# A change to a kernel

A Trainium2 kernel in Tile. Each change is traced through the code before it is run; then its result is given, and at the end why.

## The inputs

From the reference program:

~~~python
kernel_name = 'mk_seq_postln_d2_jaxref_r4_7ae0bc'
~~~

The reference program's inputs, by name, type and shape:

~~~text
L0_attn_x: float32 [2, 1024, 512]
L0_attn_cos: float32 [1024, 32]
L0_attn_sin: float32 [1024, 32]
L0_attn_Wq: float32 [512, 512]
L0_attn_Wk: float32 [512, 512]
L0_attn_Wv: float32 [512, 512]
L0_attn_Wo: float32 [512, 512]
L0_ffn_gate_up_packed: int32 [2816, 64]
L0_ffn_gate_up_scales: float16 [4, 2816]
L0_ffn_down_packed: int32 [512, 176]
L0_ffn_down_scales: float16 [11, 512]
L1_attn_Wq: float32 [32, 512]
L1_attn_Wk: float32 [32, 512]
L1_attn_Wog: float32 [512, 512]
L1_attn_Wig: float32 [512, 512]
L1_attn_Wo: float32 [512, 512]
L1_attn_g_norm_w: float32 [512]
L1_ffn_router_weight: float32 [512]
L1_ffn_router_bias: float32 [1]
L1_ffn_w1: float32 [512, 2048]
L1_ffn_b1: float32 [2048]
L1_ffn_w2: float32 [2048, 512]
L1_ffn_b2: float32 [512]
~~~

## The kernel

This version passes the check below. Lines that stand in the diff are not repeated here, as marked.

~~~python
from contextlib import ExitStack
import numpy as np
import concourse.bass as bass
import concourse.tile as tile
from concourse import mybir
from concourse._compat import with_exitstack
F32 = mybir.dt.float32
F32R = mybir.dt.float32r
F16 = mybir.dt.float16
BF16 = mybir.dt.bfloat16
I32 = mybir.dt.int32
AF = mybir.ActivationFunctionType
ALU = mybir.AluOpType
AX = mybir.AxisListType
PSUM = bass.MemoryType.PSUM
DRAM = bass.MemoryType.DRAM
P = 128
B, T, C = 2, 1024, 512
NB = 4
KC = C // P
I_FF = 1408
NI = I_FF // P
DFF = 2048
NF = DFF // P
TOPK = 512
ROW = C + 4
CH = 64
FG = 2 * NI
CODE = -(1 << 31) + 0x0E000000
UNIT = 2.0**14
def _constants():
    t = np.arange(P)
    tt, ii = t[:, None], t[None, :]
    same = (tt // CH) == (ii // CH)
    mid = (ii // CH) * CH + CH // 2 - 1
    e1 = np.where(same & (tt > mid) & (tt <= ii), 1.0, 0.0)
    e1 -= np.where(same & (tt > ii) & (tt <= mid), 1.0, 0.0)
    e2 = np.where(ii < CH, (tt > ii) & (tt < CH), (tt >= CH) & (tt <= ii)) * 1.0
    e3 = (tt <= ii) * 1.0
    parts = {
        "ident": np.eye(P),
        "cm": -np.concatenate([e1, -e1, e2, e3], axis=1),
        "suf": -1.0 * (tt > ii),
        "caus": same & (tt <= ii),
        "tril": ii < tt,
# ... lines 46 to 54 stand in the diff
        at[name] = (n, a.shape[1])
        n += a.shape[1]
    table = np.concatenate([np.asarray(a, np.float32) for a in parts.values()], axis=1)
    shift = (28 - 4 * (t % 8)).astype(np.int32)[:, None]
    return table, at, shift
_TABLE, _AT, _SHIFT = _constants()
@with_exitstack
def body(ctx: ExitStack, tc: tile.TileContext, a: dict, out: bass.AP):
    nc = tc.nc
    cpool = ctx.enter_context(tc.tile_pool(name="const", bufs=1))
    xpool = ctx.enter_context(tc.tile_pool(name="x", bufs=1))
    xtp = ctx.enter_context(tc.tile_pool(name="xT", bufs=3))
    wpool = ctx.enter_context(tc.tile_pool(name="w", bufs=1))
    sp = ctx.enter_context(tc.tile_pool(name="small", bufs=3))
    pmm = ctx.enter_context(tc.tile_pool(name="pmm", bufs=4, space=PSUM))
    pacc = ctx.enter_context(tc.tile_pool(name="pacc", bufs=4, space=PSUM))
    dram = ctx.enter_context(tc.tile_pool(name="dram", bufs=1, space=DRAM))
    def mm_bank(name):
        return pmm.tile([P, 512], F32, tag="mm", name=name)
    def acc_bank(name):
        return pacc.tile([P, 512], F32, tag="acc", name=name)
    table = cpool.tile([P, _TABLE.shape[1]], F32, name="table")
    nc.scalar.dma_start(out=table, in_=a["table"])
    def const(name):
# ... lines 79 to 86 stand in the diff
        nc.gpsimd.tensor_copy(
            x_row[blk][:, :, C:], const("place")[:, 4 * blk : 4 * blk + 4].unsqueeze(2).to_broadcast([P, 4, ROW - C])
        )
    def load_w(dst, name):
        nc.sync.dma_start(out=dst, in_=a[name].rearrange("(k p) o -> p k o", p=P))
    def load_xT(blk):
        t = xtp.tile([P, KC, 512], F32, tag="xT", name=f"x0T{blk}")
        nc.sync.dma_start(
            out=t, in_=a["xT"][:, blk * 512 : (blk + 1) * 512].rearrange("(k p) t -> p k t", p=P)
        )
        return t
    load_w(Wk, "WkT")
    xT = {0: load_xT(0)}
    load_w(Wv, "WvT")
    xT[1] = load_xT(1)
    load_w(Wq, "WqT")
    load_w(Wo, "WoT")
    for blk in range(NB):
        nc.scalar.dma_start(
            out=x_t[blk], in_=a["x"][blk * 512 : (blk + 1) * 512, :].rearrange("(c p) d -> p c d", p=P)
        )
    shift = cpool.tile([P, 1], I32, name="shift")
    nc.scalar.dma_start(out=shift, in_=a["shift"])
    gw = cpool.tile([P, KC], F32, name="gw")
    nc.scalar.dma_start(out=gw, in_=a["gw"])
    b1 = cpool.tile([P, NF], F32, name="b1")
    nc.scalar.dma_start(out=b1, in_=a["b1"])
    rw = cpool.tile([P, C], F32, name="rw")
    nc.scalar.dma_start(out=rw, in_=a["rw"].to_broadcast([P, C]))
    b2 = cpool.tile([P, C], F32, name="b2")
    nc.scalar.dma_start(out=b2, in_=a["b2"].to_broadcast([P, C]))
    rb = cpool.tile([P, 1], F32, name="rb")
    nc.scalar.dma_start(out=rb, in_=a["rb"].to_broadcast([P, 1]))
# ... lines 120 to 132 stand in the diff
        nc.vector.bn_aggr(mv, st)
    def transposed(x, name):
        pt = mm_bank(name)
        for k in range(KC):
            nc.tensor.transpose(pt[:, k * P : (k + 1) * P], x[:, k * P : (k + 1) * P], ident)
        return pt
    def transpose_block(blk, name):
        t = xtp.tile([P, KC, 512], F32, tag="xT", name=name)
        for i in range(4):
            pt = transposed(x_t[blk][:, i], f"{name}p")
            nc.scalar.copy(t[:, :, i * P : (i + 1) * P], pt.rearrange("p (k t) -> p k t", k=KC))
        return t
    def split_block(blk, name, pool):
        hi = xtp.tile([P, KC, 512], F32R, tag="xT", name=f"{name}h")
        lo = pool.tile([P, KC, 512], F32R, tag="lo", name=f"{name}l")
        for i in range(4):
            pt = transposed(x_t[blk][:, i], f"{name}p").rearrange("p (k t) -> p k t", k=KC)
            cut = slice(i * P, (i + 1) * P)
            nc.scalar.copy(hi[:, :, cut], pt)
            nc.vector.tensor_sub(lo[:, :, cut], pt, hi[:, :, cut].bitcast(F32))
        return hi, lo
    def project(ps, lhs, w, start=True, stop=True):
        for k in range(KC):
            nc.tensor.matmul(ps, lhs[:, k], w[:, k], start=start and k == 0, stop=stop and k == KC - 1)
    fp4 = ctx.enter_context(ExitStack())
    wfp4 = fp4.enter_context(tc.tile_pool(name="wfp4", bufs=1))
    wgu = wfp4.tile([P, KC, 2 * I_FF], F32R, name="wgu")
    wdn = wfp4.tile([P, NI, C], F32, name="wdn")
    gus = wfp4.tile([KC * FG, P], F16, name="gus")
    nc.scalar.dma_start(out=gus, in_=a["gus"].rearrange("k (f p) -> (k f) p", p=P))
    s1 = ctx.enter_context(ExitStack())
    wk = s1.enter_context(tc.tile_pool(name="s1", bufs=2))
    dq = s1.enter_context(tc.tile_pool(name="dq", bufs=2))
    def unpack(dst, packed, scales, n):
        pk = dq.tile([P, 704], I32, tag="pk", name="pk")[:, :n]
        src = bass.AP(packed.tensor, packed.offset, [packed.ap[0], (0, 8), packed.ap[1]])
        nc.sync.dma_start(out=pk, in_=src)
        nc.vector.tensor_scalar(pk, pk, shift, 3, ALU.logical_shift_left, ALU.arith_shift_right)
        nc.vector.tensor_scalar(pk, pk, CODE, None, ALU.bitwise_and)
        half = pk.bitcast(F16).rearrange("p (n two) -> p n two", two=2)[:, :, 1]
        if scales is None:
            nc.gpsimd.tensor_scalar(dst, half, UNIT, None, ALU.mult)
        else:
            sc = dq.tile([P, C], F16, tag="sc", name="sc")[:, :n]
            nc.sync.dma_start(out=sc, in_=scales.to_broadcast([P, n]))
            nc.vector.scalar_tensor_tensor(dst, half, UNIT, sc, ALU.mult, ALU.mult)
    def unpacking():
        n = 704
        for j in range(2 * I_FF // n):
            cut = slice(j * n, (j + 1) * n)
            for g in range(KC):
                yield wgu[:, g, cut], a["gu"][16 * g : 16 * (g + 1), cut], None, n
        for g in range(NI):
            yield wdn[:, g], a["dn"][16 * g : 16 * (g + 1), :], a["dns"][g : g + 1, :], C
    to_unpack = unpacking()
    def unpack_some(n):
        for _ in range(n):
            job = next(to_unpack, None)
            if job is not None:
                unpack(*job)
    def elu1(dst, ps):
        e = wk.tile([P, C], F32, tag="e", name="e")
        nc.vector.tensor_scalar_min(e, ps, 0.0)
        nc.scalar.activation(e, e, AF.Exp)
        nc.vector.scalar_tensor_tensor(dst, ps, 0.0, e, ALU.max, ALU.add)
    for b in range(B):
        kv = [acc_bank(f"kv{b}_{c}") for c in range(KC)]
        pending = None
        def add_kv(i, k, v):
            for c in range(KC):
                nc.tensor.matmul(
                    kv[c][:, : P + 1], k[:, c * P : (c + 1) * P], v[:, c], start=i == 0, stop=i == 7
                )
        for i in range(8):
            lhs = xT[2 * b + i // 4][:, :, (i % 4) * P : (i % 4 + 1) * P]
            kp, vp = mm_bank("kp"), mm_bank("vp")
            project(kp, lhs, Wk)
            project(vp, lhs, Wv)
            if pending is not None:
                add_kv(*pending)
            k = wk.tile([P, C], F32, tag="k", name="k")
            elu1(k, kp)
            v = wk.tile([P, KC, P + 1], F32, tag="v", name="v")
            nc.gpsimd.memset(v[:, :, P : P + 1], 1.0)
            nc.scalar.copy(v[:, :, :P], vp.rearrange("p (c e) -> p c e", c=KC))
            pending = (i, k, v)
            unpack_some(1)
        add_kv(*pending)
        kvm = wk.tile([P, KC, P + 4], F32, tag="kvm", name="kvm", bufs=1)
        heads = const("heads")
        for c in range(KC):
            nc.vector.tensor_mul(kvm[:, c, :P], kv[c][:, :P], heads[:, :P])
            nc.vector.tensor_scalar_mul(kvm[:, c, P:], heads[:, P:], kv[c][:, P : P + 1])
        for j in range(2):
            blk = 2 * b + j
            qT = []
            for c in range(KC):
                qp = mm_bank("qp")
                for k in range(KC):
                    nc.tensor.matmul(
                        qp, Wq[:, k, c * P : (c + 1) * P], xT[blk][:, k], start=k == 0, stop=k == KC - 1
                    )
                q = wk.tile([P, 512], F32, tag="q", name="q", bufs=4)
                elu1(q, qp)
                qT.append(q)
            if blk < 2:
                xT[blk + 2] = load_xT(blk + 2)
            mv = sp.tile([P, 4, 2], F32, tag="mv", name="mv")
            for i in range(4):
                oz = wk.tile([P, KC, 4, 32], F32, tag="oz", name="oz")
                for h in range(2):
                    num = mm_bank("num")[:, : 2 * (P + 4)].rearrange("p (c e) -> p c e", c=2)
                    for c in range(2):
                        nc.tensor.matmul(
                            num[:, c], qT[2 * h + c][:, i * P : (i + 1) * P], kvm[:, 2 * h + c], start=True, stop=True
                        )
                    z = sp.tile([P, 2, 4], F32, tag="z", name="z")
                    nc.vector.tensor_scalar_add(z, num[:, :, P:], 1e-6)
                    nc.vector.reciprocal(z, z)
                    nc.vector.tensor_mul(
                        oz[:, 2 * h : 2 * h + 2],
                        num[:, :, :P].rearrange("p c (h e) -> p c h e", h=4),
                        z.unsqueeze(3).to_broadcast([P, 2, 4, 32]),
                    )
                pt = transposed(oz.rearrange("p c h e -> p (c h e)"), "ozT")
                oT = wk.tile([P, KC, P], F32, tag="oT", name="oT")
                nc.scalar.copy(oT.rearrange("p k t -> p (k t)"), pt)
                ao = acc_bank("ao")
                project(ao, oT, Wo)
                x = x_t[blk][:, i]
                nc.vector.tensor_add(x, ao, x)
                row_stats(mv[:, i], x)
                unpack_some(1)
# ... lines 266 to 273 stand in the diff
        pg = mm_bank("pg")
        nc.tensor.transpose(pg[:, : KC * FG], sg, ident[: KC * FG, : KC * FG])
        scale = wk2.tile([P, KC * FG], F32, name="scale", bufs=1)
        nc.scalar.copy(scale, pg[:, : KC * FG])
        def scaled_sum(f, parts, name):
            acc = wk2.tile([P, 512], F32, tag=name, name=name)
            for k in range(KC):
                ps = mm_bank(f"{name}p")
                for x in parts:
                    nc.tensor.matmul(
                        ps, wgu[:, k, f * P : (f + 1) * P], x[:, k], start=x is parts[0], stop=x is parts[1]
                    )
                s = scale[:, k * FG + f : k * FG + f + 1]
                if k == 0:
                    nc.scalar.activation(acc, ps, AF.Copy, scale=s)
                else:
                    nc.vector.scalar_tensor_tensor(acc, ps, s, acc, ALU.mult, ALU.add)
            return acc
        for blk in range(NB):
            parts = split_block(blk, "x1T", wk2)
            yp = [acc_bank(f"yp{i}") for i in range(4)]
            pending = None
            def add_y(f, h, part):
                for i in part:
                    nc.tensor.matmul(yp[i], h[:, i * P : (i + 1) * P], wdn[:, f], start=f == 0, stop=f == NI - 1)
            for f in range(NI):
                gate = scaled_sum(f, parts, "gate")
                if pending is not None:
                    add_y(*pending, (0, 1))
                up = scaled_sum(NI + f, parts, "up")
                if pending is not None:
                    add_y(*pending, (2, 3))
                g = wk2.tile([P, 512], F32, tag="g", name="g")
                nc.scalar.activation(g, gate, AF.Silu)
                h = wk2.tile([P, 512], F32, tag="h2", name="h", bufs=3)
                nc.vector.tensor_mul(h, up, g)
                pending = (f, h)
            add_y(*pending, range(4))
            ms = sp.tile([P, 4], F32, tag="ms", name="ms")
# ... lines 313 to 320 stand in the diff
                nc.vector.scalar_tensor_tensor(x, yp[i], ms[:, i : i + 1], x, ALU.mult, ALU.add)
                row_stats(mv[:, i], x)
# ... lines 323 to 476 stand in the diff
                )
            nc.vector.tensor_scalar(
                cmp[:, i * P :], row[:, i * P :], col, None, ALU.is_gt, ALU.add, accum_out=cnt[:, i, 1:2]
            )
            nc.vector.scalar_tensor_tensor(
                cmp[:, :P], row[:, i * P : (i + 1) * P], col, const("tril"), ALU.is_equal, ALU.mult,
                accum_out=cnt[:, i, 2:3],
            )
        rank = sp.tile([P, 8], F32, tag="rank", name="rank")
        nc.vector.tensor_reduce(rank, cnt, AX.X, ALU.add)
        nc.vector.tensor_copy(index[b], rank)
        for i in range(8):
            nc.gpsimd.indirect_dma_start(
                out=picked[b][:, :],
                out_offset=bass.IndirectOffsetOnAxis(ap=index[b][:, i : i + 1], axis=0),
                in_=x_row[2 * b + i // 4][:, i % 4],
                in_offset=None,
# ... lines 494 to 516 stand in the diff
        pending = []
        def add_y(i, f, h):
            nc.tensor.matmul(yp[i], h[:, i * P : (i + 1) * P], w2[:, f], start=f == 0, stop=f == NF - 1)
        for f in range(NF):
            hp = mm_bank("hp")
            for k in range(KC):
                nc.tensor.matmul(hp, w1[:, k, f * P : (f + 1) * P], xsT[:, k], start=k == 0, stop=k == KC - 1)
            if len(pending) == 2:
# ... lines 525 to 570 stand in the diff
    def get(name):
        return np.asarray(inputs[name])
    def turned(name):
        return np.ascontiguousarray(get(name).T)
    x = get("L0_attn_x").reshape(B * T, C)
    arrays = {
        "x": np.ascontiguousarray(x),
        "xT": np.ascontiguousarray(x.T),
        "WqT": turned("L0_attn_Wq"),
        "WkT": turned("L0_attn_Wk"),
        "WvT": turned("L0_attn_Wv"),
        "WoT": turned("L0_attn_Wo"),
        "gu": turned("L0_ffn_gate_up_packed"),
        "gus": np.ascontiguousarray(get("L0_ffn_gate_up_scales")),
        "dn": turned("L0_ffn_down_packed"),
        "dns": np.ascontiguousarray(get("L0_ffn_down_scales")),
        "W1qT": turned("L1_attn_Wq"),
        "W1kT": turned("L1_attn_Wk"),
        "WogT": turned("L1_attn_Wog"),
        "WigT": turned("L1_attn_Wig"),
        "W1oT": turned("L1_attn_Wo"),
        "gw": np.ascontiguousarray(get("L1_attn_g_norm_w").reshape(KC, P).T),
        "rw": get("L1_ffn_router_weight").reshape(1, C),
        "rb": get("L1_ffn_router_bias").reshape(1, 1),
        "w1": np.ascontiguousarray(get("L1_ffn_w1")),
        "b1": np.ascontiguousarray(get("L1_ffn_b1").reshape(NF, P).T),
        "w2": np.ascontiguousarray(get("L1_ffn_w2")),
        "b2": get("L1_ffn_b2").reshape(1, C),
        "table": _TABLE,
        "shift": _SHIFT,
    }
    nc = bacc.Bacc("TRN2", target_bir_lowering=False, num_devices=1)
    aps = {
        name: nc.dram_tensor(f"in_{name}", v.shape, mybir.dt.from_np(v.dtype), kind="ExternalInput").ap()
        for name, v in arrays.items()
    }
    out = nc.dram_tensor("out", (B * T, C), F32, kind="ExternalOutput").ap()
    with tile.TileContext(nc) as tc:
        body(tc, aps, out)
    r = run_bass_kernel_spmd(nc, [{f"in_{name}": v for name, v in arrays.items()}], core_ids=[0])
    return r.results[0]["out"].reshape(B, T, C)
~~~

## The check

Each version is built for the chip and then run in the instruction-level simulator with its race detector on. The run must end, and the outputs must be finite and agree with the reference within bounds. A version can fail by a data race, a semaphore race, a deadlock, NaN or inf, wrong values, a read of memory that it has not written, or a refusal by the build. The simulator fills memory that was never written with NaN and refuses most reads of bytes that still belong to an earlier tile. Tile gives a tile its slot at its first write; tiles of one tag take their slots in the order in which the code first writes them, while other ready work may be reordered; a deadlock over slots is found when the kernel is built.

## Change 1, to the kernel above

~~~diff
--- before.py
+++ after.py
@@ -46,9 +46,8 @@
         "heads": np.concatenate([(tt // 32) == (ii // 32), (tt // 32) == np.arange(4)[None, :]], axis=1),
         "one": np.ones((P, 1)),
         "place": tt + P * np.arange(4 * NB)[None, :],
-        "eps5": np.full((P, 1), 1e-5),
-        "eps6": np.full((P, 1), 1e-6),
-        "eps5q": np.full((P, 1), 1e-5 / 4),
+        "mhalf": np.full((P, 4), -0.5),
+        "quads": (tt % 32) == (ii % 32),
     }
     at, n = {}, 0
     for name, a in parts.items():
@@ -79,8 +78,9 @@
         at, n = _AT[name]
         return table[:, at : at + n]
     ident = const("ident")
-    wa0 = wpool.tile([P, 4, KC, C], F32, tag="A", name="wa0")
-    Wq, Wk, Wv, Wo = (wa0[:, i] for i in range(4))
+    def place_w(i, name):
+        return wpool.tile([P, KC, C], F32, tag=f"A{i}", name=name)
+    Wq, Wk, Wv, Wo = (place_w(i, name) for i, name in enumerate(("Wq", "Wk", "Wv", "Wo")))
     x_row = [xpool.tile([P, 4, ROW], F32, tag=f"x{i}", name=f"x{i}") for i in range(NB)]
     x_t = [x[:, :, :C] for x in x_row]
     for blk in range(NB):
@@ -120,13 +120,16 @@
     wqk = cpool.tile([P, KC, 64], F32, name="wqk")
     nc.scalar.dma_start(out=wqk[:, :, 0:32], in_=a["W1qT"].rearrange("(k p) o -> p k o", p=P))
     nc.scalar.dma_start(out=wqk[:, :, 32:64], in_=a["W1kT"].rearrange("(k p) o -> p k o", p=P))
-    def layernorm(x, mv, eps="eps5"):
+    def layernorm(x, mv, eps=1e-5):
         n = x.shape[1]
         rs = sp.tile([P, 4], F32, tag="rs", name="rs")
-        nc.scalar.activation(rs[:, :n], mv[:, :, 1], AF.Sqrt, bias=const(eps))
-        nc.vector.reciprocal(rs[:, :n], rs[:, :n])
+        nc.vector.tensor_scalar_add(rs[:, :n], mv[:, :, 1], eps)
+        nc.gpsimd.tensor_tensor(rs[:, :n], rs[:, :n], const("mhalf")[:, :n], ALU.pow)
         for i in range(n):
             nc.vector.tensor_scalar(x[:, i], x[:, i], mv[:, i, 0:1], rs[:, i : i + 1], ALU.subtract, ALU.mult)
+    def inverse_rms(ms, eps):
+        nc.vector.tensor_scalar(ms, ms, 1.0 / C, eps, ALU.mult, ALU.add)
+        nc.gpsimd.tensor_tensor(ms, ms, const("mhalf"), ALU.pow)
     def row_stats(mv, x):
         st = sp.tile([P, 6], F32, tag="st", name="st")
         nc.vector.bn_stats(st, x)
@@ -266,8 +269,10 @@
             layernorm(x_t[blk], mv)
     unpack_some(1000)
     s1.close()
-    w1 = wpool.tile([P, KC, DFF], F32, tag="A", name="w1")
-    nc.sync.dma_start(out=w1, in_=a["w1"].rearrange("(k p) f -> p k f", p=P))
+    Wog, Wig, W1o = (place_w(i, name) for i, name in enumerate(("Wog", "Wig", "W1o")))
+    load_w(Wig, "WigT")
+    load_w(Wog, "WogT")
+    load_w(W1o, "W1oT")
     with tc.tile_pool(name="s2", bufs=2) as wk2:
         sg = wk2.tile([KC * FG, P], F32, name="sg", bufs=1)
         nc.vector.tensor_copy(sg, gus)
@@ -313,8 +318,7 @@
             for i in range(4):
                 sq = wk2.tile([P, C], F32, tag="sq", name="sq")
                 nc.scalar.activation(sq, yp[i], AF.Square, accum_out=ms[:, i : i + 1])
-            nc.scalar.activation(ms, ms, AF.Sqrt, bias=const("eps6"), scale=1.0 / C)
-            nc.vector.reciprocal(ms, ms)
+            inverse_rms(ms, 1e-6)
             mv = sp.tile([P, 4, 2], F32, tag="mv", name="mv")
             for i in range(4):
                 x = x_t[blk][:, i]
@@ -323,154 +327,173 @@
             layernorm(x_t[blk], mv)
     fp4.close()
     w34 = ctx.enter_context(tc.tile_pool(name="w34", bufs=1))
-    wa1 = w34.tile([P, 3, KC, C], F32, name="wa1")
-    for i, name in enumerate(("WogT", "WigT", "W1oT")):
-        load_w(wa1[:, i], name)
-    Wog, Wig, W1o = (wa1[:, i] for i in range(3))
+    w1 = w34.tile([P, KC, DFF], F32, name="w1")
+    nc.sync.dma_start(out=w1, in_=a["w1"].rearrange("(k p) f -> p k f", p=P))
     w2 = w34.tile([P, NF, C], F32, name="w2")
     nc.sync.dma_start(out=w2, in_=a["w2"].rearrange("(f p) d -> p f d", p=P))
+    wk = ctx.enter_context(tc.tile_pool(name="s34", bufs=1))
     picked = [dram.tile([TOPK, ROW], F32, name=f"picked{b}") for b in range(B)]
     score = [cpool.tile([P, 8], F32, name=f"score{b}") for b in range(B)]
     index = [cpool.tile([P, 8], I32, name=f"index{b}") for b in range(B)]
-    def gla(b, wk):
-        xT = [transpose_block(2 * b + g, "x2T") for g in range(2)]
-        lp = mm_bank("lp")
-        for i in range(8):
+    xT, oT, uT, tri, state, inv = {}, {}, {}, {}, {}, {}
+    def turn(blk):
+        xT[blk] = transpose_block(blk, "x2T")
+    class Gates:
+        def __init__(self, b):
+            lp = mm_bank("lp")
+            for i in range(8):
+                for k in range(KC):
+                    nc.tensor.matmul(
+                        lp[:, i * 64 : (i + 1) * 64],
+                        xT[2 * b + i // 4][:, k, (i % 4) * P : (i % 4 + 1) * P],
+                        wqk[:, k],
+                        start=k == 0,
+                        stop=k == KC - 1,
+                    )
+            lg = lp.rearrange("p (i d) -> p i d", d=64)
+            q, k, l, e = (wk.tile([P, 8, 32], F32, tag=n, name=n) for n in ("q3", "k3", "l3", "e3"))
+            kd = wk.tile([P, 8, 4, 32], F32, tag="kd", name="kd")
+            self.q, self.k, self.l, self.kd = q, k, l, kd
+            nc.scalar.activation(k, lg[:, :, 32:], AF.Exp, scale=-1.0)
+            nc.vector.tensor_scalar_add(k, k, 1.0)
+            nc.vector.reciprocal(k, k)
+            nc.scalar.activation(l, k, AF.Exp)
+            nc.scalar.activation(l, l, AF.Ln, bias=const("one"))
+            red = sp.tile([P, 8], F32, tag="red", name="red")
+            nc.vector.tensor_reduce(red, lg[:, :, :32], AX.X, ALU.max)
+            nc.vector.tensor_sub(q, lg[:, :, :32], red.unsqueeze(2).to_broadcast([P, 8, 32]))
+            nc.scalar.activation(q, q, AF.Exp)
+            den = sp.tile([P, 8], F32, tag="den", name="den")
+            nc.vector.tensor_reduce(den, q, AX.X, ALU.add)
+            nc.vector.reciprocal(den, den)
+            nc.vector.tensor_mul(q, q, den.unsqueeze(2).to_broadcast([P, 8, 32]))
+            ep = mm_bank("ep")
+            nc.tensor.matmul(ep[:, :256], const("suf"), l.rearrange("p i d -> p (i d)"), start=True, stop=True)
+            nc.scalar.activation(e.rearrange("p i d -> p (i d)"), ep[:, :256], AF.Exp)
+            nc.vector.tensor_mul(
+                kd, e.unsqueeze(2).to_broadcast([P, 8, 4, 32]), k.unsqueeze(2).to_broadcast([P, 8, 4, 32])
+            )
+    def scores(blk, gates):
+        part = slice(4 * (blk % 2), 4 * (blk % 2) + 4)
+        def flat(x):
+            return x[:, part].rearrange("p i d -> p (i d)")
+        cp = mm_bank("cp")
+        nc.tensor.matmul(cp, flat(gates.l), const("cm"), start=True, stop=True)
+        ex = wk.tile([P, 512], F32, tag="ex", name="ex")
+        nc.scalar.activation(ex, cp, AF.Exp)
+        tp = mm_bank("tp")
+        nc.tensor.transpose(tp[:, :P], flat(gates.q), ident)
+        nc.tensor.transpose(tp[:, P : 2 * P], flat(gates.k), ident)
+        qp, kp = tp[:, :P], tp[:, P : 2 * P]
+        qm, km, qk, qi = (wk.tile([P, P], F32, tag=n, name=n) for n in ("qm", "km", "qk", "qi"))
+        nc.vector.tensor_mul(qm, qp, ex[:, :P])
+        nc.vector.tensor_mul(km, kp, ex[:, P : 2 * P])
+        nc.vector.tensor_mul(qk[:, :CH], kp[:, :CH], ex[:, 256 : 256 + CH])
+        nc.vector.tensor_mul(qk[:, CH:], qp[:, CH:], ex[:, 256 + CH : 384])
+        nc.vector.tensor_mul(qi, qp, ex[:, 384:])
+        A = wk.tile([P, 4, P], F32, tag="A3", name="A3")
+        for i in range(4):
+            rows = slice(32 * i, 32 * i + 32)
+            sc = mm_bank("sc")
+            nc.tensor.matmul(sc[:, :P], km[rows], qm[rows], start=True, stop=True)
+            nc.tensor.matmul(sc[:CH, P : P + CH], qk[rows, :CH], qk[rows, CH:], start=True, stop=True)
+            nc.vector.tensor_mul(A[:, i], sc[:, :P], const("caus"))
+            nc.vector.tensor_copy(A[:CH, i, CH:], sc[:CH, P : P + CH])
+        tri[blk] = A, qi
+        own = sp.tile([P, 4], F32, tag="own", name="own")
+        nc.vector.tensor_scalar_mul(own, const("heads")[:, P:], ex[:, 511:512])
+        dp = mm_bank("dp")
+        nc.tensor.matmul(dp[:, :4], const("quads"), own, start=True, stop=True)
+        decay = sp.tile([P, 4], F32, tag="decay", name="decay")
+        nc.vector.tensor_copy(decay, dp[:, :4])
+        for i in range(4):
+            t = 4 * (blk % 2) + i
+            if t == 7:
+                continue
+            up = mm_bank("up3")
+            nc.tensor.matmul(up, gates.kd[:, t].rearrange("p r d -> p (r d)"), x_t[blk][:, i], start=True, stop=True)
+            S = wk.tile([P, C], F32, tag="S", name="S", bufs=4)
+            if t == 0:
+                nc.vector.tensor_copy(S, up)
+            else:
+                nc.vector.scalar_tensor_tensor(S, state[blk // 2, t], decay[:, i : i + 1], up, ALU.mult, ALU.add)
+            state[blk // 2, t + 1] = S
+    def attend(blk):
+        A, qi = tri[blk]
+        o = oT[blk] = wk.tile([P, KC, 512], F32, tag="oT", name="oT")
+        sum2 = wk.tile([P, 512], F32, tag="sum2", name="sum2")
+        for c in range(KC):
+            op = mm_bank("op")
+            cut = slice(c * P, (c + 1) * P)
+            for i in range(4):
+                S = state.get((blk // 2, 4 * (blk % 2) + i))
+                rows = slice(32 * i, 32 * i + 32)
+                oi = op[:, i * P : (i + 1) * P]
+                nc.tensor.matmul(oi, x_t[blk][:, i, cut], A[:, i], start=True, stop=S is None)
+                if S is not None:
+                    nc.tensor.matmul(oi, S[rows, cut], qi[rows], start=False, stop=True)
+            nc.scalar.copy(o[:, c], op)
+            if c == 0:
+                nc.scalar.activation(sum2, op, AF.Square)
+            else:
+                sq = wk.tile([P, 512], F32, tag="junk", name="sq", bufs=2)
+                nc.scalar.activation(sq, op, AF.Square)
+                nc.gpsimd.tensor_add(sum2, sum2, sq)
+        return sum2
+    def rms(blk, sum2):
+        mp = mm_bank("mp")
+        for i in range(4):
+            nc.tensor.matmul(mp[:, i : i + 1], sum2[:, i * P : (i + 1) * P], const("one"), start=True, stop=True)
+        ms = inv[blk] = sp.tile([P, 4], F32, tag="ms3", name="ms3")
+        nc.vector.tensor_scalar(ms, mp[:, :4], 1.0 / C, 1e-5, ALU.mult, ALU.add)
+        nc.gpsimd.tensor_tensor(ms, ms, const("mhalf"), ALU.pow)
+    banks = {}
+    def gate(blk, m, first=True, last=True):
+        cut = slice(m * P, (m + 1) * P)
+        if first:
+            go = banks[m] = acc_bank("go")
             for k in range(KC):
-                nc.tensor.matmul(
-                    lp[:, i * 64 : (i + 1) * 64],
-                    xT[i // 4][:, k, (i % 4) * P : (i % 4 + 1) * P],
-                    wqk[:, k],
-                    start=k == 0,
-                    stop=k == KC - 1,
-                )
-        lg = lp.rearrange("p (i d) -> p i d", d=64)
-        q = wk.tile([P, 8, 32], F32, tag="q3", name="q3", bufs=1)
-        k = wk.tile([P, 8, 32], F32, tag="k3", name="k3", bufs=1)
-        l = wk.tile([P, 8, 32], F32, tag="l3", name="l3", bufs=1)
-        red = sp.tile([P, 8], F32, tag="red", name="red")
-        nc.vector.tensor_reduce(red, lg[:, :, :32], AX.X, ALU.max)
-        nc.vector.tensor_sub(q, lg[:, :, :32], red.unsqueeze(2).to_broadcast([P, 8, 32]))
-        nc.scalar.activation(k, lg[:, :, 32:], AF.Sigmoid)
-        nc.scalar.activation(q, q, AF.Exp)
-        nc.scalar.activation(l, k, AF.Exp)
-        nc.scalar.activation(l, l, AF.Ln, bias=const("one"))
-        den = sp.tile([P, 8], F32, tag="den", name="den")
-        nc.vector.tensor_reduce(den, q, AX.X, ALU.add)
-        nc.vector.reciprocal(den, den)
-        nc.vector.tensor_mul(q, q, den.unsqueeze(2).to_broadcast([P, 8, 32]))
-        ep = mm_bank("ep")
-        nc.tensor.matmul(ep[:, :256], const("suf"), l.rearrange("p i d -> p (i d)"), start=True, stop=True)
-        ks = wk.tile([P, 8, 32], F32, tag="ks", name="ks", bufs=1)
-        nc.scalar.activation(ks.rearrange("p i d -> p (i d)"), ep[:, :256], AF.Exp)
-        nc.vector.tensor_mul(ks, ks, k)
-        kd = wk.tile([P, 8, 4, 32], F32, tag="kd", name="kd", bufs=1)
-        nc.gpsimd.tensor_copy(kd, ks.unsqueeze(2).to_broadcast([P, 8, 4, 32]))
-        l4 = wk.tile([P, 8, 4, 32], F32, tag="l4", name="l4", bufs=1)
-        nc.gpsimd.tensor_copy(l4, l.unsqueeze(2).to_broadcast([P, 8, 4, 32]))
-        dp = mm_bank("dp")
-        for i in range(8):
-            nc.tensor.matmul(
-                dp[:, i : i + 1], l4[:, i].rearrange("p r d -> p (r d)"), const("one"), start=True, stop=True
+                nc.tensor.matmul(go, Wig[:, k, cut], xT[blk][:, k], start=k == 0, stop=False)
+        if last:
+            go = banks.pop(m)
+            for k in range(KC):
+                nc.tensor.matmul(go, Wog[:, k, cut], oT[blk][:, k], start=False, stop=k == KC - 1)
+            if m == 0:
+                uT[blk] = place_w(3, "uT")
+            sil = wk.tile([P, 512], F32, tag="sil", name="sil", bufs=2)
+            nc.scalar.activation(sil, go, AF.Silu)
+            nc.vector.scalar_tensor_tensor(uT[blk][:, m], oT[blk][:, m], gw[:, m : m + 1], sil, ALU.mult, ALU.mult)
+    def finish(blk):
+        mv = sp.tile([P, 4, 2], F32, tag="mv", name="mv")
+        for i in range(4):
+            ao = acc_bank("ao3")
+            project(ao, uT[blk][:, :, i * P : (i + 1) * P], W1o)
+            x = x_t[blk][:, i]
+            nc.vector.scalar_tensor_tensor(x, ao, inv[blk][:, i : i + 1], x, ALU.mult, ALU.add)
+            row_stats(mv[:, i], x)
+        layernorm(x_t[blk], mv)
+        b, g = blk // 2, blk % 2
+        for i in range(4):
+            junk = wk.tile([P, C], F32, tag="junk", name="junk", bufs=2)
+            nc.vector.scalar_tensor_tensor(
+                junk, x_t[blk][:, i], 1.0, rw, ALU.mult, ALU.mult, accum_out=score[b][:, 4 * g + i : 4 * g + i + 1]
             )
-        decay = sp.tile([P, 8], F32, tag="decay", name="decay")
-        nc.scalar.activation(decay, dp[:, :8], AF.Exp, scale=-1.0)
-        S = None
-        for g in range(2):
-            blk = 2 * b + g
-            part = slice(4 * g, 4 * g + 4)
-            def flat(x):
-                return x[:, part].rearrange("p i d -> p (i d)")
-            cp = mm_bank("cp")
-            nc.tensor.matmul(cp, flat(l), const("cm"), start=True, stop=True)
-            ex = wk.tile([P, 512], F32, tag="ex", name="ex", bufs=1)
-            nc.scalar.activation(ex, cp, AF.Exp)
-            tp = mm_bank("tp")
-            nc.tensor.transpose(tp[:, :P], flat(q), ident)
-            nc.tensor.transpose(tp[:, P : 2 * P], flat(k), ident)
-            qp, kp = tp[:, :P], tp[:, P : 2 * P]
-            qm = wk.tile([P, P], F32, tag="qm", name="qm")
-            km = wk.tile([P, P], F32, tag="km", name="km")
-            qk = wk.tile([P, P], F32, tag="qk", name="qk")
-            qi = wk.tile([P, P], F32, tag="qi", name="qi")
-            nc.vector.tensor_mul(qm, qp, ex[:, :P])
-            nc.vector.tensor_mul(km, kp, ex[:, P : 2 * P])
-            nc.vector.tensor_mul(qk[:, :CH], kp[:, :CH], ex[:, 256 : 256 + CH])
-            nc.vector.tensor_mul(qk[:, CH:], qp[:, CH:], ex[:, 256 + CH : 384])
-            nc.vector.tensor_mul(qi, qp, ex[:, 384:])
-            o = wk.tile([P, 4, C], F32, tag="o", name="o", bufs=1)
-            ms = sp.tile([P, 4], F32, tag="ms", name="ms3")
-            for i in range(4):
-                t = 4 * g + i
-                v = x_t[blk][:, i]
-                rows = slice(32 * i, 32 * i + 32)
-                sc = mm_bank("sc")
-                nc.tensor.matmul(sc[:, :P], km[rows], qm[rows], start=True, stop=True)
-                nc.tensor.matmul(sc[:CH, P : P + CH], qk[rows, :CH], qk[rows, CH:], start=True, stop=True)
-                A = wk.tile([P, P], F32, tag="A3", name="A3")
-                nc.vector.tensor_mul(A, sc[:, :P], const("caus"))
-                nc.vector.tensor_copy(A[:CH, CH:], sc[:CH, P : P + CH])
-                op = acc_bank("op")
-                if S is not None:
-                    nc.tensor.matmul(op, qi[rows], S[rows], start=True, stop=False)
-                nc.tensor.matmul(op, A, v, start=S is None, stop=True)
-                if t < 7:
-                    up = mm_bank("up3")
-                    nc.tensor.matmul(up, kd[:, t].rearrange("p r d -> p (r d)"), v, start=True, stop=True)
-                    Sn = wk.tile([P, C], F32, tag="S", name="S")
-                    if S is None:
-                        nc.vector.tensor_copy(Sn, up)
-                    else:
-                        nc.vector.scalar_tensor_tensor(Sn, S, decay[:, t : t + 1], up, ALU.mult, ALU.add)
-                    S = Sn
-                nc.scalar.copy(o[:, i], op)
-                sq = wk.tile([P, C], F32, tag="sq3", name="sq3")
-                nc.scalar.activation(sq, op, AF.Square, accum_out=ms[:, i : i + 1])
-            nc.scalar.activation(ms, ms, AF.Sqrt, bias=const("eps5"), scale=1.0 / C)
-            nc.vector.reciprocal(ms, ms)
-            mv = sp.tile([P, 4, 2], F32, tag="mv", name="mv")
-            for i in range(4):
-                pt = transposed(o[:, i], "oT3")
-                oT = wk.tile([P, KC, P], F32, tag="oT3", name="oT3")
-                nc.scalar.copy(oT.rearrange("p k t -> p (k t)"), pt)
-                go = acc_bank("go")
-                project(go, xT[g][:, :, i * P : (i + 1) * P], Wig, stop=False)
-                project(go, oT, Wog, start=False)
-                u = wk.tile([P, C], F32, tag="u", name="u")
-                nc.scalar.activation(u, go, AF.Silu)
-                nc.vector.scalar_tensor_tensor(u, o[:, i], ms[:, i : i + 1], u, ALU.mult, ALU.mult)
-                pt = transposed(u, "uT")
-                uT = wk.tile([P, KC, P], F32, tag="uT", name="uT")
-                nc.vector.tensor_mul(
-                    uT, pt.rearrange("p (k t) -> p k t", k=KC), gw.unsqueeze(2).to_broadcast([P, KC, P])
-                )
-                ao = acc_bank("ao3")
-                project(ao, uT, W1o)
-                x = x_t[blk][:, i]
-                nc.vector.tensor_add(x, ao, x)
-                row_stats(mv[:, i], x)
-            layernorm(x_t[blk], mv)
-            for i in range(4):
-                sq = wk.tile([P, C], F32, tag="sq3", name="sq3")
-                nc.vector.scalar_tensor_tensor(
-                    sq, x_t[blk][:, i], 1.0, rw, ALU.mult, ALU.mult,
-                    accum_out=score[b][:, 4 * g + i : 4 * g + i + 1],
-                )
-        nc.vector.tensor_scalar_add(score[b], score[b], rb)
-    def route(b, wk):
+        if g:
+            nc.vector.tensor_scalar_add(score[b], score[b], rb)
+    def route(b):
         s = score[b]
-        row = wk.tile([P, T], F32, tag="row", name="row", bufs=1)
+        row = xtp.tile([P, KC, 512], F32, tag="xT", name="row").rearrange("p k t -> p (k t)")[:, :T]
         for h in range(2):
             rp = mm_bank("rp")
             for i in range(4):
                 col = s[:, 4 * h + i : 4 * h + i + 1]
                 nc.tensor.transpose(rp[:, i * P : (i + 1) * P], col.to_broadcast([P, P]), ident)
             nc.scalar.copy(row[:, h * 512 : (h + 1) * 512], rp)
-        cnt = wk.tile([P, 8, 3], F32, tag="cnt", name="cnt", bufs=1)
+        cnt = sp.tile([P, 8, 3], F32, tag="cnt", name="cnt")
         nc.gpsimd.memset(cnt, 0.0)
         for i in range(8):
             col = s[:, i : i + 1]
-            cmp = wk.tile([P, T], BF16, tag="sq3", name="cmp")
+            cmp = wk.tile([P, T], BF16, tag="junk", name="cmp", bufs=2)
             if i:
                 nc.vector.tensor_scalar(
                     cmp[:, : i * P], row[:, : i * P], col, None, ALU.is_ge, ALU.add, accum_out=cnt[:, i, 0:1]
@@ -494,23 +517,29 @@
                 bounds_check=TOPK - 1,
                 oob_is_err=False,
             )
-    def unpicked(b, wk):
+    def unpicked(b):
         for g in range(2):
             blk = 2 * b + g
             mv = sp.tile([P, 4, 2], F32, tag="mv", name="mv")
             for i in range(4):
                 row_stats(mv[:, i], x_t[blk][:, i])
-            layernorm(x_t[blk], mv, "eps5q")
+            layernorm(x_t[blk], mv, 0.25e-5)
             nc.sync.dma_start(
                 out=out[blk * 512 : (blk + 1) * 512, :].rearrange("(c p) d -> p c d", p=P), in_=x_t[blk]
             )
-    def ffn(b, wk):
-        xs = wk.tile([P, 4, ROW], F32, tag="o", name="xs", bufs=1)
-        nc.sync.dma_start(out=xs, in_=picked[b].rearrange("(c p) d -> p c d", p=P))
+    def fetch(b):
+        xs = wk.tile([P, 4, C], F32, tag="oT", name="xs") if b == 0 else place_w(3, "xs")
+        rows = picked[b].rearrange("(c p) d -> p c d", p=P)
+        nc.sync.dma_start(out=xs, in_=rows[:, :, :C])
+        place = sp.tile([P, 4], F32, tag="placef", name="placef")
+        nc.sync.dma_start(out=place, in_=rows[:, :, C])
         xsT = xtp.tile([P, KC, 512], F32, tag="xT", name="xsT")
         for i in range(4):
             pt = transposed(xs[:, i], "xsTp")
             nc.scalar.copy(xsT[:, :, i * P : (i + 1) * P], pt.rearrange("p (k t) -> p k t", k=KC))
+        return xs, place, xsT
+    def ffn(b, got, beside):
+        xs, placef, xsT = got
         yp = [acc_bank(f"zp{i}") for i in range(4)]
         place = sp.tile([P, 4], I32, tag="place", name="place")
         weight = sp.tile([P, 4], F32, tag="weight", name="weight")
@@ -525,46 +554,66 @@
                 for i in range(4):
                     add_y(i, *pending[0])
                 pending.pop(0)
-            h = wk.tile([P, 512], F32, tag=("u", "uT")[f % 2], name="h4")
+            h = wk.tile([P, 512], F32, tag=("sil", "sil", "h4")[f % 3], name="h4", bufs=(2, 2, 1)[f % 3])
             nc.scalar.activation(h, hp, AF.Gelu_apprx_tanh, bias=b1[:, f : f + 1])
             pending.append((f, h))
+            if f in beside:
+                beside[f]()
             if f == 4:
-                nc.vector.tensor_copy(place, xs[:, :, C])
+                nc.vector.tensor_copy(place, placef)
                 for i in range(4):
-                    sq = wk.tile([P, C], F32, tag="sq3", name="sq3")
+                    junk = wk.tile([P, C], F32, tag="junk", name="junk", bufs=2)
                     nc.vector.scalar_tensor_tensor(
-                        sq, xs[:, i, :C], 1.0, rw, ALU.mult, ALU.mult, accum_out=weight[:, i : i + 1]
+                        junk, xs[:, i], 1.0, rw, ALU.mult, ALU.mult, accum_out=weight[:, i : i + 1]
                     )
                 nc.vector.tensor_scalar(weight, weight, rb, 0.5, ALU.add, ALU.mult)
                 nc.scalar.activation(weight, weight, AF.Tanh)
                 nc.vector.tensor_scalar(weight, weight, 0.25, 0.25, ALU.mult, ALU.add)
                 for i in range(4):
-                    x = xs[:, i, :C]
+                    x = xs[:, i]
                     nc.vector.scalar_tensor_tensor(x, b2, weight[:, i : i + 1], x, ALU.mult, ALU.add)
-            if f == 8:
-                unpicked(b, wk)
         for i in range(4):
             for f, h in pending:
                 add_y(i, f, h)
-            x = xs[:, i, :C]
+            x = xs[:, i]
             nc.vector.scalar_tensor_tensor(x, yp[i], weight[:, i : i + 1], x, ALU.mult, ALU.add)
             mv = sp.tile([P, 1, 2], F32, tag="mv4", name="mv4")
             row_stats(mv[:, 0], x)
-            layernorm(xs[:, i : i + 1, :C], mv, "eps5q")
+            layernorm(xs[:, i : i + 1], mv, 0.25e-5)
             nc.gpsimd.indirect_dma_start(
                 out=out[:, :],
                 out_offset=bass.IndirectOffsetOnAxis(ap=place[:, i : i + 1], axis=0),
-                in_=xs[:, i, :C],
+                in_=xs[:, i],
                 in_offset=None,
                 bounds_check=B * T - 1,
                 oob_is_err=False,
             )
-    with tc.tile_pool(name="s34", bufs=2) as wk:
-        for b in range(B):
-            gla(b, wk)
-            route(b, wk)
-        for b in range(B):
-            ffn(b, wk)
+    turn(0)
+    turn(1)
+    gates = Gates(0)
+    for m in range(KC):
+        gate(0, m, last=False)
+    turn(2)
+    scores(0, gates)
+    for blk in range(NB):
+        sum2 = attend(blk)
+        if blk:
+            finish(blk - 1)
+        if blk == 2:
+            route(0)
+        for m in range(KC):
+            gate(blk, m, first=blk > 0)
+            if m == 0:
+                rms(blk, sum2)
+                if blk == 1:
+                    turn(3)
+                    gates = Gates(1)
+                if blk < 3:
+                    scores(blk + 1, gates)
+    got = fetch(0)
+    finish(3)
+    ffn(0, got, {2: lambda: route(1), 8: lambda: unpicked(0), 12: lambda: unpicked(1)})
+    ffn(1, fetch(1), {})
 def kernel(**inputs):
     import concourse.bacc as bacc
     from concourse.bass_utils import run_bass_kernel_spmd
~~~

### Trace

1. Hunks in order.
- Table: the `eps*` columns go; `mhalf` [P,4] and `quads` [P,128] come in.
- `place_w`: tags `A0`..`A3` in `wpool` (bufs=1) replace the single tag `A`.
- `layernorm`, `inverse_rms`: Sqrt and reciprocal become a VectorE add and a GpSimd `ALU.pow` on SBUF.
- After `s1.close()`: `Wog`, `Wig`, `W1o` take `A0`..`A2`.
- `w1` moves to `w34`; pool `s34` (bufs=1) opens for the rest of the body.
- `gla` splits into `turn`, `Gates`, `scores`, `attend`, `rms`, `gate`, `finish`, with tags `S` (4 slots), `oT`, `A3`, `qi`, `junk` (2), `sil` (2), and `uT` on wpool `A3`.
- `route`: `row` moves to tag `xT` (3 slots).
- `fetch`: `xs` on `oT` or wpool `A3`; a new DMA of `rows[:, :, C]`.
- `ffn`: `h` on `sil`/`h4`; `beside` hooks; new call order.

2. SBUF space per partition in the last stage.
- cpool: `table` has about 1320 columns, 5.3 KiB; `rw` and `b2` 4; `wqk` 1; small tiles under 1. About 11 KiB.
- `xpool` 4×8256 B = 32.3 KiB, `xtp` 24, `wpool` 32, `w34` 64, `sp` about 2.
- `s34`: four gate tiles 4, `kd` 4, `ex` 2, `qm/km/qk/qi` 2, `A3` 2, `S` 8, `oT` 8, `sum2` 2, `junk` 4, `sil` 4, `h4` 2 = 42.
The total is about 207 KiB, within 5 KiB of the roughly 208 KiB usable, so bytes follow. `table`: 128+512+128+128+128+132+1+16+4+128 = 1305 columns = 5220 B, padded 5248. cpool: 5248+4096+1024+64 (`b1`)+7×32 = 10656. `sp`, three slots of 14 tags at 32 B plus `cnt` at 96 B: 3×(15×32+96) at most = 1728. Sum: 10656+33024+24576+32768+65536+43008+1728 = 211296 B, against 208×1024 = 212992. It fits by about 1.7 KiB on that approximate limit.

3. Tag `acc`, 4 banks. The four `gate(0, m, last=False)` calls hold all four until `gate(0, m)` finishes each. Does anything take an `acc` bank in between? `turn(2)`, `scores(0)` and `attend(0)` use `mm_bank` only, and `finish` is skipped by `if blk:`. The `beside` hooks (`route`, `unpicked`) run while `zp0..3` hold all four banks, and they use `mm_bank` or none. No fifth request blocks.

4. Tag `xT`, order of first writes: xT0, xT1, xT2, xT3, `row`(0), `xsT`(0), `row`(1), `xsT`(1).
- xT3 needs xT0 free: last read in `gate(0,·)`, before.
- `row`(0) in blk 2 needs xT1 free: last read in `gate(1,3)`.
- `xsT`(0) comes after `gate(3,·)`, so xT2 and xT3 are free.
- `row`(1) is live beside `xsT`(0) only.
At most three are live.

5. Tag `S`, 4 slots. `scores(0)` writes state[0,1..4]. `attend(0)` reads 1..3. `scores(1)` runs after it: state 5, 6, 7 take the slots of 1, 2, 3; `t == 7` is skipped; state 4 stays. `attend(1)` reads 4..7. `scores(2)` writes [1,1..4] after `attend(1)`. Keys `(blk // 2, t)` match; `state.get((1,0))` is None, which gives `stop=True`. Four slots suffice.

6. Single-slot tags.
- `oT`(blk+1) needs every `gate(blk, m)` done; they precede `attend(blk+1)`.
- `uT`(blk) needs `finish(blk-1)`, called before the gate loop. `uT`(0) follows `Wo`, finished in stage 1.
- `Gates(1)` rewrites `q3`, `kd` after `scores(1)`, which ran during blk 0.
- `A3`, `qi` of `scores(blk+1)` follow `attend(blk)`.
- `xs`(0) follows `gate(3,3)`; `xs`(1) follows `finish(3)`.
- `h`: f=0,1 on `sil`, 2 on `h4`; f=0 is consumed at f=2 and f=3 reuses its slot; the last pair, f=14 (`h4`) and 15 (`sil`), drains in the tail.
Every release precedes the next write in code order.

7. Does `finish` overwrite `x_t[blk]` before its use as v? `scores(blk)` and `attend(blk)` read it earlier, and `turn(3)` reads `x_t[3]` long before `finish(3)`. `route(0)` follows `finish(1)`, which adds `rb` under `if g:`. `unpicked(b)` follows `route(b)` (hooks 2, 8, 12), and precedes the scatter into `out`.

8. Values.
- `k = 1/(1+exp(-z))` is the sigmoid.
- `ex[:, 511]` is column 127 of `e3`: exp(−Σl) at partition 32i+d. `own[p,j]` keeps it where p//32 = j; `quads` copies it to every partition with the same d. This equals the old `decay`.
- `op` = vᵀA + Sᵀqi is the transpose of the old output; `S[rows]` and `qi[rows]` start on the same partition.
- `go` is transposed likewise; `gw[:, m]` scales by channel on partitions; the rms factor is per token and moves past `W1o` through `inv`.
The arithmetic agrees.

9. Written-bits in `op`. For each i, `start=True` clears the bank's bits and sets columns i; the second matmul adds to those columns before the next `start`. The Trainium skill (PSUM — Partial Sum Buffer) states that matmuls complete in program order and earlier columns keep their data. Sums stay right provided the traced order on the tile is kept. A collision risk remains: the `S[rows]` matmuls have K=32 and share a bank. The removed code paired `qi[rows]` with `A` in one bank, but there is a difference: row tiles 32, 64, 96 now write one bank in turn. A full-array matmul onto other columns stands between each two, using every row group. The rule concerns different row tiles of one tiling mode, so a conflict is possible, not shown.

10. `ALU.pow` on GpSimd: all operands are SBUF fp32, shapes [P,n], so the PSUM ban holds; `rms` evacuates `mp` with VectorE first. Whether GpSimd accepts pow the Trainium skill does not say. It stays open.

11. The new DMA in `fetch`: `nc.sync.dma_start(out=place, in_=rows[:, :, C])`. `picked[b]` is [512, 516]. The source pattern is p with step 516 and count 128, then c with step 128×516 = 66048 and count 4. The integer index removes the d axis, so the last dimension has step 66048, not 1. The Trainium skill (DMA: Bandwidth & Descriptors) states that such a last dimension lowers to one descriptor per element and should be rearranged. That gives 512 four-byte descriptors, under the 65,535 limit, so the hardware allows it. The old load took whole 516-element rows, and every other plain DMA printed has a contiguous last dimension; this is the first strided one, and the operand most exposed to a builder check. The bytes are written: ranks 0..511 each scatter a full `x_row` row, column C included.

12. Weighing. Slots, ordering and values close in steps 3 to 8. Three build-time exposures remain: the element-strided DMA of step 11, pow on GpSimd, and a space margin under 2 KiB against an approximate limit. All are met at build, before the possible bank conflict of step 9. None is proven by printed lines, but together they outweigh a pass; the forecast is a refusal, with `rows[:, :, C]` the likeliest place.

Verdict before the run: the build refuses it (chance of passing: 40 in 100).

### Result

The version failed with a data race.

~~~text
PsumBankConflict: PSUM bank conflict (core 0): PE WRITE(op_3729) and the earlier PE WRITE(op_3729) both use PSUM bank 2, partitions 0-31, and nothing orders them: the earlier instruction is PE instruction #1509 and engine PE is only synchronized with PE instructions through #1504. PSUM collision: two Tensor Engine matmuls from different row tiles (stationary operands at SBUF partitions 32 and 64, tiling mode 32x128) write the same PSUM bank quadrant (partitions 0-127 and 0-127) without ordering. The PE array runs different row tiles of one tiling mode concurrently; on trn2 this is NRT error 1004 (PSUM_COLLISION) at 4 or more fp32 columns per matmul and silently wrong sums at 1-2 columns.
Prior Instruction I-3732 :  PE Matmult out=[dt.float32@op_3729_set+128:[[512, 128], [1, 128]]] in=[dt.float32@qi_3678_set+4096:[[128, 32], [1, 128]], dt.float32@S_3713_set+16384:[[512, 32], [1, 128]]] start_tensor_calc=False stop_tensor_calc=True tile_size=(32, 128) tile_position=(32, 0) 
Current Instruction I-3734 :  PE Matmult wait:S[DVE_49]>=731 out=[dt.float32@op_3729_set+256:[[512, 128], [1, 128]]] in=[dt.float32@qi_3678_set+8192:[[128, 32], [1, 128]], dt.float32@S_3717_set+32768:[[512, 32], [1, 128]]] start_tensor_calc=False stop_tensor_calc=True tile_size=(32, 128) tile_position=(64, 0) 
~~~

## Trying a fix

Step 9 found this: bank 2 is `op`; prior I-3732 and current I-3734 are the `S[rows]` matmuls of i=1 and i=2, row tiles 32 and 64. The full-array matmul between them orders nothing. Masking `qi` to K=128 removes every row tile from `op`.

~~~diff
--- before.py
+++ after.py
@@ -400,7 +400,11 @@
             nc.vector.tensor_mul(A[:, i], sc[:, :P], const("caus"))
             nc.vector.tensor_copy(A[:CH, i, CH:], sc[:CH, P : P + CH])
-        tri[blk] = A, qi
         own = sp.tile([P, 4], F32, tag="own", name="own")
         nc.vector.tensor_scalar_mul(own, const("heads")[:, P:], ex[:, 511:512])
+        qz = wk.tile([P, 4, P], F32, tag="ex", name="qz")
+        nc.vector.tensor_mul(
+            qz, qi.unsqueeze(1).to_broadcast([P, 4, P]), const("heads")[:, P:].unsqueeze(2).to_broadcast([P, 4, P])
+        )
+        tri[blk] = A, qz
         dp = mm_bank("dp")
         nc.tensor.matmul(dp[:, :4], const("quads"), own, start=True, stop=True)
@@ -428,9 +432,8 @@
             for i in range(4):
                 S = state.get((blk // 2, 4 * (blk % 2) + i))
-                rows = slice(32 * i, 32 * i + 32)
                 oi = op[:, i * P : (i + 1) * P]
                 nc.tensor.matmul(oi, x_t[blk][:, i, cut], A[:, i], start=True, stop=S is None)
                 if S is not None:
-                    nc.tensor.matmul(oi, S[rows, cut], qi[rows], start=False, stop=True)
+                    nc.tensor.matmul(oi, S[:, cut], qi[:, i], start=False, stop=True)
             nc.scalar.copy(o[:, c], op)
             if c == 0:
~~~

All writes to `op` become full-array matmuls, and the zeros leave only block i of `S`, which is finite on all 128 partitions. `qz` takes the single `ex` slot after the last read of `ex`, and `attend(blk)` finishes with it before `scores(blk + 1)`, so no space is added. In `sc` each bank keeps one row tile. The remaining risk is a later fault that the first one hid. Chance of passing: 82 in 100.

The patched version passed the check.

The run confirms that with K=128 operands no conflict in `op` remains and that nothing hidden fails the check; the patched version was not run on a chip. The patch cures the fault. It gives up the 32-row tiles in `op` and one overlap: `qz` holds the single `ex` slot until `attend(blk)` has read it, so the next block's `ex` waits. "Orders nothing" is the checker's finding, not a chip result. No other printed place needs mending.

## Why change 1 failed

The rule is in the Trainium skill (PSUM — Partial Sum Buffer): different row tiles of one tiling mode may not write one bank × quadrant unsynchronized, whatever the columns. The old code was protected by `op = acc_bank("op")` inside the i loop, one bank per row tile.

On a chip the skill reports error 1004 at 4 or more columns, here 128; whether the intervening full-array matmul prevents the overlap was not run on a chip.

The trace in hindsight. Step 9 found the lines, then discounted them: "A full-array matmul onto other columns stands between each two, using every row group." The checker did not accept that matmul as ordering. Its list is also short: in blocks 1 and 3, i = 0 has a state too, so row tile 0 writes that bank as well.

Step 12 ranked three unproven refusals higher. The build accepted `ALU.pow` on GpSimd, `rows[:, :, C]` and the space, and the patched version keeps them. Step 11 had itself computed the DMA as legal.

Step 2 miscounts: `sp` has 15 tags of 32 B plus `cnt`, not 14; its product already uses 15, so 1728 B stands. Its 1.7 KiB margin rested on an approximate limit; the patched version reuses the `ex` slot and leaves the total as it was.

To carry over. When a change gathers several matmuls into one PSUM tile, list the start partition and K of each one's operands: two different row tiles of one tiling mode (here K=32 at different start partitions) that write the same bank and quadrant need to be ordered or kept apart, for example by separate banks, a wait or an explicit drain between them, or K=128 operands. Disjoint columns do not separate them, and the checker does not count a full-array matmul between them as ordering.
